# Pairing the last, half-height tile of CIN layers 1 and 2 with its neighbour, with per-tile partition counts, a full-width replicated load and a shifted ScalarE epilogue

A Trainium2 kernel in raw Bass, reviewed for correctness before it was run.

## The reference

~~~python
import numpy as np
import jax
import jax.numpy as jnp
def _softmax(x, axis=-1):
    return jax.nn.softmax(x, axis=axis)
def _gelu(x):
    return jax.nn.gelu(x, approximate=True)
def _silu(x):
    return jax.nn.silu(x)
def _sigmoid(x):
    return jax.nn.sigmoid(x)
def _layernorm(x, axis=-1, eps=1e-05):
    m = jnp.mean(x, axis=axis, keepdims=True)
    v = jnp.var(x, axis=axis, keepdims=True)
    return (x - m) / jnp.sqrt(v + eps)
def _scatter_add(tgt, idx, src, axis=0):
    return tgt.at[idx].add(src)
def _segment_sum(src, seg, n):
    return jax.ops.segment_sum(src, seg, n)
kernel_name = 'mk_dlrm_tower_d1_rec_r8_a2801a'
def setup_inputs(seed: int=0):
    np.random.seed(seed)
    _w = jnp.asarray
    def _rec_inputs():
        import jax
        import jax.numpy as jnp
        _tk = jax.random.key(seed)
        dense_ctx = jax.random.normal(jax.random.fold_in(_tk, 190), (512, 16), jnp.float32)
        ids = jnp.stack([jax.random.randint(jax.random.fold_in(_tk, 200 + f), (512,), 0, v, jnp.int32) for f, v in enumerate([1250, 1000, 125000, 1250, 1250, 125000, 125000, 125000, 125000, 1250, 1250, 12500, 12500, 1000, 1000, 12500, 1250, 1250, 12500, 12500, 12500, 1250, 12500, 125000, 125000, 1250, 125000, 1250, 12500, 1000, 125000, 125000, 12500, 1000, 125000, 1000, 1250, 1250, 12500])], axis=1)
        tbl_0 = 0.05 * jax.random.normal(jax.random.fold_in(_tk, 500 + 0), (1250, 16), jnp.float32)
        tbl_1 = 0.05 * jax.random.normal(jax.random.fold_in(_tk, 500 + 1), (1000, 16), jnp.float32)
        tbl_2 = 0.05 * jax.random.normal(jax.random.fold_in(_tk, 500 + 2), (125000, 16), jnp.float32)
        tbl_3 = 0.05 * jax.random.normal(jax.random.fold_in(_tk, 500 + 3), (1250, 16), jnp.float32)
        tbl_4 = 0.05 * jax.random.normal(jax.random.fold_in(_tk, 500 + 4), (1250, 16), jnp.float32)
        tbl_5 = 0.05 * jax.random.normal(jax.random.fold_in(_tk, 500 + 5), (125000, 16), jnp.float32)
        tbl_6 = 0.05 * jax.random.normal(jax.random.fold_in(_tk, 500 + 6), (125000, 16), jnp.float32)
        tbl_7 = 0.05 * jax.random.normal(jax.random.fold_in(_tk, 500 + 7), (125000, 16), jnp.float32)
        tbl_8 = 0.05 * jax.random.normal(jax.random.fold_in(_tk, 500 + 8), (125000, 16), jnp.float32)
        tbl_9 = 0.05 * jax.random.normal(jax.random.fold_in(_tk, 500 + 9), (1250, 16), jnp.float32)
        tbl_10 = 0.05 * jax.random.normal(jax.random.fold_in(_tk, 500 + 10), (1250, 16), jnp.float32)
        tbl_11 = 0.05 * jax.random.normal(jax.random.fold_in(_tk, 500 + 11), (12500, 16), jnp.float32)
        tbl_12 = 0.05 * jax.random.normal(jax.random.fold_in(_tk, 500 + 12), (12500, 16), jnp.float32)
        tbl_13 = 0.05 * jax.random.normal(jax.random.fold_in(_tk, 500 + 13), (1000, 16), jnp.float32)
        tbl_14 = 0.05 * jax.random.normal(jax.random.fold_in(_tk, 500 + 14), (1000, 16), jnp.float32)
        tbl_15 = 0.05 * jax.random.normal(jax.random.fold_in(_tk, 500 + 15), (12500, 16), jnp.float32)
        tbl_16 = 0.05 * jax.random.normal(jax.random.fold_in(_tk, 500 + 16), (1250, 16), jnp.float32)
        tbl_17 = 0.05 * jax.random.normal(jax.random.fold_in(_tk, 500 + 17), (1250, 16), jnp.float32)
        tbl_18 = 0.05 * jax.random.normal(jax.random.fold_in(_tk, 500 + 18), (12500, 16), jnp.float32)
        tbl_19 = 0.05 * jax.random.normal(jax.random.fold_in(_tk, 500 + 19), (12500, 16), jnp.float32)
        tbl_20 = 0.05 * jax.random.normal(jax.random.fold_in(_tk, 500 + 20), (12500, 16), jnp.float32)
        tbl_21 = 0.05 * jax.random.normal(jax.random.fold_in(_tk, 500 + 21), (1250, 16), jnp.float32)
        tbl_22 = 0.05 * jax.random.normal(jax.random.fold_in(_tk, 500 + 22), (12500, 16), jnp.float32)
        tbl_23 = 0.05 * jax.random.normal(jax.random.fold_in(_tk, 500 + 23), (125000, 16), jnp.float32)
        tbl_24 = 0.05 * jax.random.normal(jax.random.fold_in(_tk, 500 + 24), (125000, 16), jnp.float32)
        tbl_25 = 0.05 * jax.random.normal(jax.random.fold_in(_tk, 500 + 25), (1250, 16), jnp.float32)
        tbl_26 = 0.05 * jax.random.normal(jax.random.fold_in(_tk, 500 + 26), (125000, 16), jnp.float32)
        tbl_27 = 0.05 * jax.random.normal(jax.random.fold_in(_tk, 500 + 27), (1250, 16), jnp.float32)
        tbl_28 = 0.05 * jax.random.normal(jax.random.fold_in(_tk, 500 + 28), (12500, 16), jnp.float32)
        tbl_29 = 0.05 * jax.random.normal(jax.random.fold_in(_tk, 500 + 29), (1000, 16), jnp.float32)
        tbl_30 = 0.05 * jax.random.normal(jax.random.fold_in(_tk, 500 + 30), (125000, 16), jnp.float32)
        tbl_31 = 0.05 * jax.random.normal(jax.random.fold_in(_tk, 500 + 31), (125000, 16), jnp.float32)
        tbl_32 = 0.05 * jax.random.normal(jax.random.fold_in(_tk, 500 + 32), (12500, 16), jnp.float32)
        tbl_33 = 0.05 * jax.random.normal(jax.random.fold_in(_tk, 500 + 33), (1000, 16), jnp.float32)
        tbl_34 = 0.05 * jax.random.normal(jax.random.fold_in(_tk, 500 + 34), (125000, 16), jnp.float32)
        tbl_35 = 0.05 * jax.random.normal(jax.random.fold_in(_tk, 500 + 35), (1000, 16), jnp.float32)
        tbl_36 = 0.05 * jax.random.normal(jax.random.fold_in(_tk, 500 + 36), (1250, 16), jnp.float32)
        tbl_37 = 0.05 * jax.random.normal(jax.random.fold_in(_tk, 500 + 37), (1250, 16), jnp.float32)
        tbl_38 = 0.05 * jax.random.normal(jax.random.fold_in(_tk, 500 + 38), (12500, 16), jnp.float32)
        _rk = jax.random.fold_in(_tk, 7)
        W_top1 = 0.0606339 * jax.random.normal(jax.random.fold_in(_tk, 801), (272, 512), jnp.float32)
        W_top2 = 0.0441942 * jax.random.normal(jax.random.fold_in(_tk, 802), (512, 256), jnp.float32)
        W_top3 = 0.0625 * jax.random.normal(jax.random.fold_in(_tk, 803), (256, 1), jnp.float32)
        b_top1 = jnp.zeros((512,), jnp.float32)
        b_top2 = jnp.zeros((256,), jnp.float32)
        return (dense_ctx, ids, tbl_0, tbl_1, tbl_2, tbl_3, tbl_4, tbl_5, tbl_6, tbl_7, tbl_8, tbl_9, tbl_10, tbl_11, tbl_12, tbl_13, tbl_14, tbl_15, tbl_16, tbl_17, tbl_18, tbl_19, tbl_20, tbl_21, tbl_22, tbl_23, tbl_24, tbl_25, tbl_26, tbl_27, tbl_28, tbl_29, tbl_30, tbl_31, tbl_32, tbl_33, tbl_34, tbl_35, tbl_36, tbl_37, tbl_38, W_top1, b_top1, W_top2, b_top2, W_top3)
    dense_ctx, ids, tbl_0, tbl_1, tbl_2, tbl_3, tbl_4, tbl_5, tbl_6, tbl_7, tbl_8, tbl_9, tbl_10, tbl_11, tbl_12, tbl_13, tbl_14, tbl_15, tbl_16, tbl_17, tbl_18, tbl_19, tbl_20, tbl_21, tbl_22, tbl_23, tbl_24, tbl_25, tbl_26, tbl_27, tbl_28, tbl_29, tbl_30, tbl_31, tbl_32, tbl_33, tbl_34, tbl_35, tbl_36, tbl_37, tbl_38, W_top1, b_top1, W_top2, b_top2, W_top3 = _rec_inputs()
    def _L0_rec_setup():
        import jax, jax.numpy as jnp
        import numpy as np
        B, F0, D = (256, 39, 16)
        LAYER_SIZES = [128, 128, 128]
        key = jax.random.key(seed)
        ks = jax.random.split(key, 1 + 2 * len(LAYER_SIZES))
        inputs = jax.random.normal(ks[0], (B, F0, D), dtype=jnp.float32)
        out = {'inputs': inputs}
        field_nums = [F0]
        for i, size in enumerate(LAYER_SIZES):
            fk = field_nums[-1]
            fan_in = F0 * fk
            scale = np.sqrt(2.0 / (fan_in + size)).astype(np.float32)
            out[f'w{i}'] = jax.random.normal(ks[1 + 2 * i], (F0, fk, size), dtype=jnp.float32) * scale
            out[f'b{i}'] = jnp.zeros((size,), dtype=jnp.float32)
            field_nums.append(size // 2)
        return out
    _L0_rec_all = _L0_rec_setup()
    _L0_rec_in = {k: v for k, v in _L0_rec_all.items() if k in ('w0', 'w1', 'w2', 'b0', 'b1', 'b2')}
    del _L0_rec_all
    return {'dense_ctx': dense_ctx, 'ids': ids, 'tbl_0': tbl_0, 'tbl_1': tbl_1, 'tbl_2': tbl_2, 'tbl_3': tbl_3, 'tbl_4': tbl_4, 'tbl_5': tbl_5, 'tbl_6': tbl_6, 'tbl_7': tbl_7, 'tbl_8': tbl_8, 'tbl_9': tbl_9, 'tbl_10': tbl_10, 'tbl_11': tbl_11, 'tbl_12': tbl_12, 'tbl_13': tbl_13, 'tbl_14': tbl_14, 'tbl_15': tbl_15, 'tbl_16': tbl_16, 'tbl_17': tbl_17, 'tbl_18': tbl_18, 'tbl_19': tbl_19, 'tbl_20': tbl_20, 'tbl_21': tbl_21, 'tbl_22': tbl_22, 'tbl_23': tbl_23, 'tbl_24': tbl_24, 'tbl_25': tbl_25, 'tbl_26': tbl_26, 'tbl_27': tbl_27, 'tbl_28': tbl_28, 'tbl_29': tbl_29, 'tbl_30': tbl_30, 'tbl_31': tbl_31, 'tbl_32': tbl_32, 'tbl_33': tbl_33, 'tbl_34': tbl_34, 'tbl_35': tbl_35, 'tbl_36': tbl_36, 'tbl_37': tbl_37, 'tbl_38': tbl_38, 'W_top1': W_top1, 'b_top1': b_top1, 'W_top2': W_top2, 'b_top2': b_top2, 'W_top3': W_top3, 'L0_rec_w0': _L0_rec_in['w0'], 'L0_rec_w1': _L0_rec_in['w1'], 'L0_rec_w2': _L0_rec_in['w2'], 'L0_rec_b0': _L0_rec_in['b0'], 'L0_rec_b1': _L0_rec_in['b1'], 'L0_rec_b2': _L0_rec_in['b2']}
def reference(dense_ctx, ids, tbl_0, tbl_1, tbl_2, tbl_3, tbl_4, tbl_5, tbl_6, tbl_7, tbl_8, tbl_9, tbl_10, tbl_11, tbl_12, tbl_13, tbl_14, tbl_15, tbl_16, tbl_17, tbl_18, tbl_19, tbl_20, tbl_21, tbl_22, tbl_23, tbl_24, tbl_25, tbl_26, tbl_27, tbl_28, tbl_29, tbl_30, tbl_31, tbl_32, tbl_33, tbl_34, tbl_35, tbl_36, tbl_37, tbl_38, W_top1, b_top1, W_top2, b_top2, W_top3, L0_rec_w0, L0_rec_w1, L0_rec_w2, L0_rec_b0, L0_rec_b1, L0_rec_b2):
    import jax
    import jax.numpy as jnp
    def _L0_rec_ref(inputs, w0, w1, w2, b0, b1, b2):
        import jax, jax.numpy as jnp
        import numpy as np
        B, F0, D = (256, 39, 16)
        LAYER_SIZES = [128, 128, 128]
        x0 = inputs
        xk = inputs
        params = [(w0, b0), (w1, b1), (w2, b2)]
        n_layers = len(params)
        direct = []
        for idx, (W, b) in enumerate(params):
            z = jnp.einsum('bhd,bkd,hks->bsd', x0, xk, W) + b[None, :, None]
            z = jax.nn.relu(z)
            if idx != n_layers - 1:
                half = z.shape[1] // 2
                xk = z[:, :half, :]
                direct.append(z[:, half:, :])
            else:
                direct.append(z)
        logit = jnp.sum(jnp.concatenate(direct, axis=1), axis=-1)
        return logit
    e = jnp.stack([tbl_0[ids[:, 0]], tbl_1[ids[:, 1]], tbl_2[ids[:, 2]], tbl_3[ids[:, 3]], tbl_4[ids[:, 4]], tbl_5[ids[:, 5]], tbl_6[ids[:, 6]], tbl_7[ids[:, 7]], tbl_8[ids[:, 8]], tbl_9[ids[:, 9]], tbl_10[ids[:, 10]], tbl_11[ids[:, 11]], tbl_12[ids[:, 12]], tbl_13[ids[:, 13]], tbl_14[ids[:, 14]], tbl_15[ids[:, 15]], tbl_16[ids[:, 16]], tbl_17[ids[:, 17]], tbl_18[ids[:, 18]], tbl_19[ids[:, 19]], tbl_20[ids[:, 20]], tbl_21[ids[:, 21]], tbl_22[ids[:, 22]], tbl_23[ids[:, 23]], tbl_24[ids[:, 24]], tbl_25[ids[:, 25]], tbl_26[ids[:, 26]], tbl_27[ids[:, 27]], tbl_28[ids[:, 28]], tbl_29[ids[:, 29]], tbl_30[ids[:, 30]], tbl_31[ids[:, 31]], tbl_32[ids[:, 32]], tbl_33[ids[:, 33]], tbl_34[ids[:, 34]], tbl_35[ids[:, 35]], tbl_36[ids[:, 36]], tbl_37[ids[:, 37]], tbl_38[ids[:, 38]]], axis=1)
    z = _L0_rec_ref(e, L0_rec_w0, L0_rec_w1, L0_rec_w2, L0_rec_b0, L0_rec_b1, L0_rec_b2)
    z = z.reshape(z.shape[0], -1)
    h = jnp.concatenate([z, dense_ctx], axis=1)
    h = jnp.maximum(h @ W_top1 + b_top1, 0.0)
    h = jnp.maximum(h @ W_top2 + b_top2, 0.0)
    y = h @ W_top3
    return y
_drawn_inputs = setup_inputs
def setup_inputs(seed=0):
    import zlib
    import numpy as np
    out = dict(_drawn_inputs(seed))
    spreads = {'b_top1': (0.0, 2.0),
     'b_top2': (0.0, 2.0),
     'L0_rec_b0': (0.0, 0.345),
     'L0_rec_b1': (0.0, 0.572),
     'L0_rec_b2': (0.0, 0.8)}
    factors = {'tbl_0': 8.0,
     'tbl_1': 8.0,
     'tbl_2': 8.0,
     'tbl_3': 8.0,
     'tbl_4': 8.0,
     'tbl_5': 8.0,
     'tbl_6': 8.0,
     'tbl_7': 8.0,
     'tbl_8': 8.0,
     'tbl_9': 8.0,
     'tbl_10': 8.0,
     'tbl_11': 8.0,
     'tbl_12': 8.0,
     'tbl_13': 8.0,
     'tbl_14': 8.0,
     'tbl_15': 8.0,
     'tbl_16': 8.0,
     'tbl_17': 8.0,
     'tbl_18': 8.0,
     'tbl_19': 8.0,
     'tbl_20': 8.0,
     'tbl_21': 8.0,
     'tbl_22': 8.0,
     'tbl_23': 8.0,
     'tbl_24': 8.0,
     'tbl_25': 8.0,
     'tbl_26': 8.0,
     'tbl_27': 8.0,
     'tbl_28': 8.0,
     'tbl_29': 8.0,
     'tbl_30': 8.0,
     'tbl_31': 8.0,
     'tbl_32': 8.0,
     'tbl_33': 8.0,
     'tbl_34': 8.0,
     'tbl_35': 8.0,
     'tbl_36': 8.0,
     'tbl_37': 8.0,
     'tbl_38': 8.0,
     'L0_rec_w0': 8.0,
     'L0_rec_w1': 6.474,
     'L0_rec_w2': 4.746,
     'dense_ctx': 8.0}
    for name, (base, spread) in spreads.items():
        noise = np.random.default_rng([zlib.crc32(name.encode()), seed]).standard_normal(out[name].shape)
        drawn = base * np.exp(spread * noise) if base else spread * noise
        out[name] = jnp.asarray(drawn.astype(out[name].dtype))
    for name, factor in factors.items():
        out[name] = (out[name] * factor).astype(out[name].dtype)
    return out
~~~

## The kernel before

This version passed the check below.

~~~python
import numpy as np
import concourse.bass as bass
from concourse import mybir
from contextlib import ExitStack
B, F, D = 512, 39, 16
SIZES = [1250, 1000, 125000, 1250, 1250, 125000, 125000, 125000, 125000, 1250, 1250, 12500, 12500,
         1000, 1000, 12500, 1250, 1250, 12500, 12500, 12500, 1250, 12500, 125000, 125000, 1250,
         125000, 1250, 12500, 1000, 125000, 125000, 12500, 1000, 125000, 1000, 1250, 1250, 12500]
S, HALF = 128, 64
BC = 32
N = BC * D
C = B // BC
GR, GB = 3, 11
G0 = [0, GB, BC - GB]
GP = GR * F
SH = (F + 1) // 2
T0 = -(-SH // GR)
ROWS = F + SH - 1
T1 = -(-F // 2)
QT = T1 // 4
DENSE = 16
H1, H2 = 512, 256
WHOLE, LOW_DVE, LOW_POOL = "whole", "low part by VectorE", "low part by GpSimd"
LETTER = {"w": WHOLE, "d": LOW_DVE, "p": LOW_POOL}
KINDS = {1: "wpdpdpdpwww", 0: "ddww", 2: "wpdpdpdpwww"}
def groups_of(layer, tiles, partitions):
    found, t = [], 0
    for letter in KINDS[layer]:
        n = 2 if t + 1 < tiles and partitions[t] == partitions[t + 1] else 1
        if t + n == tiles - 1 and n == 2 and tiles % 2 == 0:
            n = 1
        found.append((layer, t, n, partitions[t], LETTER[letter]))
        t += n
    assert t == tiles
    return found
L1_GROUPS = groups_of(1, T1, [S] * (T1 - 1) + [HALF])
L0_GROUPS = groups_of(0, T0, [GP] * (T0 - 1) + [(SH - GR * (T0 - 1)) * F])
L2_GROUPS = groups_of(2, T1, [S] * (T1 - 1) + [HALF])
BODY = L1_GROUPS + L0_GROUPS + L2_GROUPS
N1, N0 = len(L1_GROUPS), len(L0_GROUPS)
LAYER0 = range(N1, N1 + N0)
SPLIT = [i for i, g in enumerate(BODY) if g[4] != WHOLE]
RING = 6
PART_RING = 4
TURN = -(-len(BODY) // RING) * RING
PART_TURN = -(-len(SPLIT) // PART_RING) * PART_RING
WHOLES = [i for i, g in enumerate(BODY) if g[4] == WHOLE]
WEIGHT_ORDER = [*LAYER0, *range(N1), *range(N1 + N0, len(BODY))]
LOW_LAG = 2
COUNTED = {
    "all": lambda g: True,
    "split": lambda g: g[4] != WHOLE,
    LOW_DVE: lambda g: g[4] == LOW_DVE,
    LOW_POOL: lambda g: g[4] == LOW_POOL,
}
def count(what, c, index):
    counts = COUNTED[what]
    in_layer0 = sum(counts(BODY[i]) for i in LAYER0)
    here = sum(counts(g) for g in BODY[:index + 1])
    if isinstance(c, int) and c == -1:
        return here - sum(counts(g) for g in L1_GROUPS)
    if isinstance(c, int) and c == C - 1 and index >= N1 + N0:
        here -= in_layer0
    return c * sum(counts(g) for g in BODY) + (in_layer0 + here)
def before_in_slot(c, position, ring, turn, members):
    back = 0
    while True:
        position -= ring
        if position < 0:
            position, back = position + turn, back + 1
        if position >= len(members):
            continue
        index = members[position]
        if isinstance(c, int):
            if c - back < -1:
                return None
            if c - back == -1 and index not in LAYER0:
                continue
            if c - back == C - 1 and index in LAYER0:
                continue
        return c - back, index
def dlrm_cin_kernel(nc, ids, base, tables, dense, w0a, w0b, b0, bx0, w1, b1, bx1, w2, b2,
                    wt1, bt1, wt2, bt2, wt3, out):
    fp32, fp32r, i32 = mybir.dt.float32, mybir.dt.float32r, mybir.dt.int32
    ALU, ACT, AX = mybir.AluOpType, mybir.ActivationFunctionType, mybir.AxisListType
    RELU = ACT.Relu
    ctx = ExitStack()
    with ctx:
        def sb(name, shape, dt=fp32):
            return ctx.enter_context(nc.sbuf_tensor(name, shape, dt))
        def bank(name):
            return ctx.enter_context(nc.psum_tensor(name, [128, N], fp32))
        def sem(name):
            return ctx.enter_context(nc.semaphore(name))
        x0_rows = nc.dram_tensor("x0_rows", [C, ROWS, N], fp32, kind="Internal")
        ids_sb = sb("ids_sb", [GP, C * GB], i32)
        base_sb = sb("base_sb", [GP, 1], i32)
        rows_sb = sb("rows_sb", [GP, GB], i32)
        fence = sb("fence", [1, 1], i32)
        gathered = sb("gathered", [GP, GB * D])
        x0_same = sb("x0_same", [GP, N])
        x0_shifted = sb("x0_shifted", [GP, T0, N])
        x0_rep = sb("x0_rep", [128, 2 * T1, N])
        products = sb("products", [128, RING, 2, N])
        high = sb("high", [128, PART_RING, 2, N], fp32r)
        low = sb("low", [128, PART_RING, 2, N], fp32r)
        w_whole = sb("w_whole", [128, len(BODY) - len(SPLIT), 2, S])
        w_high = sb("w_high", [128, len(SPLIT), 2, S], fp32r)
        w_low = sb("w_low", [128, len(SPLIT), 2, S], fp32r)
        b0_sb, bx0_sb = sb("b0_sb", [128, 1]), sb("bx0_sb", [128, 1])
        b1_sb, bx1_sb = sb("b1_sb", [128, 1]), sb("bx1_sb", [128, 1])
        b2_sb = sb("b2_sb", [128, 1])
        direct01 = sb("direct01", [128, N])
        direct2 = sb("direct2", [128, N])
        logit01 = sb("logit01", [128, B])
        logit2 = sb("logit2", [128, B])
        bt1_sb = sb("bt1_sb", [128, H1 // 128])
        bt2_sb = sb("bt2_sb", [128, H2 // 128])
        def staged(first, p, tiles):
            flat = x0_rep[0:p, T1:2 * T1, :].rearrange("p t n -> p (t n)")
            return flat[:, first * S:(first + tiles) * S].rearrange("p (t s) -> p t s", s=S)
        w0a_sb, w0b_sb, w0_sb = staged(0, GP, T0), staged(T0, GP, T0), staged(2 * T0, GP, T0)
        w1_sb, w2_sb = staged(3 * T0, 128, T1), staged(3 * T0 + T1, 128, T1)
        w_sb = [w0_sb, w1_sb, w2_sb]
        wt1_sb = x0_rep[:, 0:2, :]
        wt1d_sb = x0_rep[0:DENSE, 2, :]
        dense_sb = x0_rep[0:DENSE, 3, :]
        wt2_sb = x0_rep[:, 4:4 + H1 * H2 // (128 * N), :].rearrange("p a n -> p (a n)") \
            .rearrange("p (t m) -> p t m", m=H2)
        wt3_sb = x0_rep[:, 4 + H1 * H2 // (128 * N), 0:H2 // 128]
        hidden1 = products[:, 0:2, :, :].rearrange("p a b n -> p (a b) n")
        hidden2 = products[:, 2, :, :]
        y_sb = products[0:1, 3, 0, :]
        z = [bank("z0"), bank("z1"), bank("z2")]
        xk = [bank("xk0"), bank("xk1")]
        spare = [bank("spare0"), bank("spare1"), bank("spare2")]
        z_hidden1 = [spare[0], spare[1], spare[2], z[0]]
        z_hidden2 = [z[1], xk[0]]
        z_y = xk[1]
        ids_loaded = sem("ids_loaded")
        rows_made = sem("rows_made")
        gather_done = sem("gather_done")
        x0_written = sem("x0_written")
        w0_loaded = sem("w0_loaded")
        w0_added = sem("w0_added")
        w0_folded = sem("w0_folded")
        w1_loaded = sem("w1_loaded")
        w2_loaded = sem("w2_loaded")
        w_rounded = sem("w_rounded")
        w_copied = sem("w_copied")
        biases_loaded = sem("biases_loaded")
        top_loaded = sem("top_loaded")
        l0_loaded = sem("l0_loaded")
        rep_loaded = [sem(f"rep_loaded{q}") for q in range(4)]
        made = sem("made")
        rounded = sem("rounded")
        low_by = {LOW_DVE: sem("low_by_dve"), LOW_POOL: sem("low_by_pool")}
        used = sem("used")
        xk0_ready, xk1_ready = sem("xk0_ready"), sem("xk1_ready")
        direct0_ready, direct1_ready = sem("direct0_ready"), sem("direct1_ready")
        direct2_ready = sem("direct2_ready")
        logit01_ready, logit2_ready = sem("logit01_ready"), sem("logit2_ready")
        hidden1_done, hidden1_ready = sem("hidden1_done"), sem("hidden1_ready")
        hidden2_done, hidden2_ready = sem("hidden2_done"), sem("hidden2_ready")
        y_done, y_ready = sem("y_done"), sem("y_ready")
        stored = sem("stored")
        def part_slot(index):
            return SPLIT.index(index) % PART_RING
        def wait_slot(engine, c, index):
            before = before_in_slot(c, index, RING, TURN, range(len(BODY)))
            if before:
                kind = BODY[before[1]][4]
                engine.wait_ge(used if kind == WHOLE else low_by[kind],
                               count("all" if kind == WHOLE else kind, *before))
        def wait_part_slot(engine, c, index):
            before = before_in_slot(c, SPLIT.index(index), PART_RING, PART_TURN, SPLIT)
            if before:
                engine.wait_ge(used, count("all", *before))
        def low_part(engine, ops, c, index):
            _, _, n, p, kind = BODY[index]
            wait_part_slot(engine, c, index)
            engine.wait_ge(rounded, count("split", c, index))
            slot = part_slot(index)
            ops.tensor_tensor(low[0:p, slot, 0:n, :], products[0:p, index % RING, 0:n, :],
                              high[0:p, slot, 0:n, :].bitcast(fp32), ALU.subtract).then_inc(low_by[kind], 1)
        block = ctx.enter_context(nc.Block())
        WRITES = 2 * GR
        L0_LOADS = 2 * GR
        @block.sync
        def _(sp):
            def load_layer0(c):
                for r in range(GR):
                    n = T0 if GR * (T0 - 1) + r < SH else T0 - 1
                    sp.dma_start(x0_same[r * F:(r + 1) * F, :],
                                 x0_rows[bass.ds(c, 1), 0:F, :].rearrange("a k n -> (a k) n")).then_inc(l0_loaded, 16)
                    src = x0_rows[bass.ds(c, 1), r:r + F, :].rearrange("a k n -> (a k) n").unsqueeze(1)
                    src = bass.AP(src.tensor, src.offset, [[N, F], [GR * N, n], [1, N]])
                    sp.dma_start(x0_shifted[r * F:(r + 1) * F, 0:n, :], src).then_inc(l0_loaded, 16)
            def load_replicated(c, half):
                for q in range(4):
                    for e in range(2):
                        n = QT if 2 * (QT * (q + 1) - 1) + e < F else QT - 1
                        src = x0_rows[bass.ds(c, 1), 2 * QT * q + e:2 * QT * q + e + 1, :]
                        src = bass.AP(src.tensor, src.offset, [[0, HALF], [2 * N, n], [1, N]])
                        sp.dma_start(x0_rep[e * HALF:(e + 1) * HALF, bass.ds(half * T1 + QT * q, n), :],
                                     src).then_inc(rep_loaded[q], 16)
            def write_x0(c):
                for first, last in ((0, F), (F, ROWS)):
                    for g in range(GR):
                        skip = max(0, (G0[g - 1] + GB if g else 0) - G0[g])
                        cols = slice((G0[g] + skip) * D, (G0[g] + GB) * D)
                        sp.dma_start(x0_rows[bass.ds(c, 1), first:last, cols].rearrange("a k n -> (a k) n"),
                                     gathered[g * F:g * F + last - first, skip * D:GB * D]).then_inc(x0_written, 16)
            sp.dma_start(ids_sb[:, :], ids).then_inc(ids_loaded, 16)
            sp.dma_start(base_sb[:, :], base).then_inc(ids_loaded, 16)
            sp.dma_start(w0a_sb, w0a).then_inc(w0_loaded, 16)
            sp.dma_start(w0b_sb, w0b).then_inc(w0_loaded, 16)
            for c in range(2):
                sp.wait_ge(gather_done, 16 * GB * (c + 1))
                write_x0(c)
                sp.wait_ge(x0_written, 16 * WRITES * (c + 1))
                if c:
                    sp.wait_ge(made, count("all", c - 2, N1 + N0 - 1))
                load_layer0(c)
                if c:
                    sp.wait_ge(w_copied, len(BODY))
                    for q in range(4):
                        sp.wait_ge(rep_loaded[q], 32 * c)
                load_replicated(c, c)
            with sp.Fori(1, C // 2) as pair:
                for half in range(2):
                    c = pair * 2 + half
                    for q in range(4):
                        sp.wait_ge(rep_loaded[q], 32 * c)
                    sp.wait_ge(gather_done, 16 * GB * (c + 1))
                    write_x0(c)
                    sp.wait_ge(x0_written, 16 * WRITES * (c + 1))
                    sp.wait_ge(made, count("all", c - 2, N1 + N0 - 1))
                    load_layer0(c)
                    sp.wait_ge(made, count("all", c - 2, len(BODY) - 1))
                    load_replicated(c, half)
            sp.wait_ge(made, count("all", C - 2, len(BODY) - 1))
            sp.dma_start(dense_sb, dense).then_inc(top_loaded, 16)
            sp.dma_start(wt1_sb, wt1[0:256, :].rearrange("(t p) m -> p t m", p=128)).then_inc(top_loaded, 16)
            sp.dma_start(wt1d_sb, wt1[256:256 + DENSE, :]).then_inc(top_loaded, 16)
            sp.dma_start(wt2_sb, wt2.rearrange("(t p) m -> p t m", p=128)).then_inc(top_loaded, 16)
            sp.dma_start(wt3_sb, wt3).then_inc(top_loaded, 16)
            sp.wait_ge(y_ready, 1)
            sp.dma_start(out.rearrange("b a -> a b"), y_sb).then_inc(stored, 16)
            sp.wait_ge(stored, 16)
        @block.gpsimd
        def _(pool):
            def make_rows(c, first=False):
                if not first:
                    pool.wait_ge(gather_done, 16 * GB * c)
                    pool.wait_ge(x0_written, 16 * WRITES * c)
                nc.gpsimd.tensor_tensor(rows_sb[:, :], ids_sb[:, bass.ds(c * GB, GB)],
                                        base_sb[:, 0:1].broadcast_to([GP, GB]), ALU.add).then_inc(rows_made, 1)
            def gather(j):
                pool.indirect_dma_start(out=gathered[:, j * D:(j + 1) * D], out_offset=None, in_=tables,
                                        in_offset=bass.IndirectOffsetOnAxis(ap=rows_sb[:, j:j + 1], axis=0)) \
                    .then_inc(gather_done, 16)
            def body(c, gathers=True):
                last = isinstance(c, int) and c == C - 1
                mine = [i for i, g in enumerate(BODY) if g[4] == LOW_POOL and not (last and i in LAYER0)]
                if gathers:
                    make_rows(c + 2)
                sent = 0
                for n, index in enumerate(mine):
                    if gathers and n == 0:
                        pool.wait_ge(rows_made, c + 3)
                    low_part(pool, nc.gpsimd, c, index)
                    if gathers:
                        for j in range(sent, GB * (n + 1) // len(mine)):
                            gather(j)
                        sent = GB * (n + 1) // len(mine)
            pool.wait_ge(ids_loaded, 32)
            for c in range(2):
                make_rows(c, first=(c == 0))
                pool.wait_ge(rows_made, c + 1)
                for j in range(GB):
                    gather(j)
            for index in LAYER0:
                if BODY[index][4] == LOW_POOL:
                    low_part(pool, nc.gpsimd, -1, index)
            body(0)
            with pool.Fori(1, C - 2) as c:
                body(c)
            body(C - 2, gathers=False)
            body(C - 1, gathers=False)
        @block.vector
        def _(dve):
            def multiply(c, index):
                layer, t, n, p, _ = BODY[index]
                if layer == 0:
                    rep, row = x0_shifted[0:p, t:t + n, :], x0_same[0:p, :]
                else:
                    rep, row = x0_rep[0:p, bass.ds(c % 2 * T1 + t, n), :], xk[layer - 1][0:p, :]
                nc.vector.tensor_tensor(products[0:p, index % RING, 0:n, :], rep,
                                        row.unsqueeze(1).broadcast_to([p, n, N]), ALU.mult).then_inc(made, 1)
            def logits01(c):
                dve.wait_ge(direct1_ready, c + 1)
                nc.vector.tensor_reduce(logit01[:, bass.ds(c * BC, BC)],
                                        direct01[:, :].rearrange("s (b d) -> s b d", d=D),
                                        axis=AX.X, op=ALU.add).then_inc(logit01_ready, 1)
            def logits2(c):
                dve.wait_ge(direct2_ready, c + 1)
                nc.vector.tensor_reduce(logit2[:, bass.ds(c * BC, BC)],
                                        direct2[:, :].rearrange("s (b d) -> s b d", d=D),
                                        axis=AX.X, op=ALU.add).then_inc(logit2_ready, 1)
            def body(c, indices):
                late = []
                for index in indices:
                    layer, t, n, _, kind = BODY[index]
                    if layer == 1:
                        if t == 0:
                            dve.wait_ge(xk0_ready, c + 1)
                        for q in {t // QT, (t + n - 1) // QT}:
                            dve.wait_ge(rep_loaded[q], 32 * (c + 1))
                    if layer == 0 and t == 0:
                        dve.wait_ge(l0_loaded, 16 * L0_LOADS * (c + 2))
                    if layer == 2 and t == 0:
                        dve.wait_ge(xk1_ready, c + 1)
                    wait_slot(dve, c, index)
                    multiply(c, index)
                    if kind == LOW_DVE:
                        late.append(index)
                    while late and late[0] <= index - LOW_LAG:
                        low_part(dve, nc.vector, c, late.pop(0))
                    if index == 4 and not (isinstance(c, int) and c == 0):
                        logits2(c - 1)
                    if index == N1 + N0 + 4:
                        logits01(c)
                for index in late:
                    low_part(dve, nc.vector, c, index)
            everything = range(len(BODY))
            dve.wait_ge(w0_loaded, 32)
            nc.vector.tensor_tensor(w0_sb, w0a_sb, w0b_sb, ALU.add).then_inc(w0_added, 1)
            dve.wait_ge(w0_added, 1)
            nc.vector.tensor_copy(w0_sb[0:F, 0, :], w0a_sb[0:F, 0, :]).then_inc(w0_folded, 1)
            dve.wait_ge(w0_folded, 1)
            for n_taken, index in enumerate(WEIGHT_ORDER):
                layer, t, n, p, kind = BODY[index]
                if index == 0:
                    dve.wait_ge(w1_loaded, 32)
                if index == N1 + N0:
                    dve.wait_ge(w2_loaded, 32)
                if kind == WHOLE:
                    nc.vector.tensor_copy(w_whole[0:p, WHOLES.index(index), 0:n, :],
                                          w_sb[layer][0:p, t:t + n, :]).then_inc(w_copied, 1)
                else:
                    at = SPLIT.index(index)
                    dve.wait_ge(w_rounded, sum(BODY[i][4] != WHOLE for i in WEIGHT_ORDER[:n_taken + 1]))
                    nc.vector.tensor_tensor(w_low[0:p, at, 0:n, :], w_sb[layer][0:p, t:t + n, :],
                                            w_high[0:p, at, 0:n, :].bitcast(fp32),
                                            ALU.subtract).then_inc(w_copied, 1)
            body(-1, LAYER0)
            body(0, everything)
            with dve.Fori(1, C - 1) as c:
                body(c, everything)
            body(C - 1, [i for i in everything if i not in LAYER0])
            logits2(C - 1)
        @block.tensor
        def _(pe):
            tiles = [T0, T1, T1]
            def contract(c, index):
                layer, t, n, p, kind = BODY[index]
                slot, out = index % RING, z[layer][:, :]
                if kind == WHOLE:
                    at = WHOLES.index(index)
                    pe.wait_ge(made, count("all", c, index))
                    for i in range(n):
                        mm = nc.tensor.matmul(out, w_whole[0:p, at, i, :], products[0:p, slot, i, :],
                                              start=(t + i == 0), stop=(t + i == tiles[layer] - 1))
                else:
                    at, part = SPLIT.index(index), part_slot(index)
                    pe.wait_ge(rounded, count("split", c, index))
                    for i in range(n):
                        nc.tensor.matmul(out, w_high[0:p, at, i, :], high[0:p, part, i, :],
                                         start=(t + i == 0), stop=False)
                        nc.tensor.matmul(out, w_low[0:p, at, i, :], high[0:p, part, i, :], start=False, stop=False)
                    pe.wait_ge(low_by[kind], count(kind, c, index))
                    for i in range(n):
                        mm = nc.tensor.matmul(out, w_high[0:p, at, i, :], low[0:p, part, i, :],
                                              start=False, stop=(t + i == tiles[layer] - 1))
                mm.then_inc(used, 1)
            def body(c, indices):
                first = isinstance(c, int) and c == 0
                for index in indices:
                    layer, t = BODY[index][:2]
                    if t == 0 and layer == 0 and not (isinstance(c, int) and c < 0):
                        pe.wait_ge(direct0_ready, c + 1)
                    if t == 0 and layer == 1 and not first:
                        pe.wait_ge(direct1_ready, c)
                    if t == 0 and layer == 2 and not first:
                        pe.wait_ge(direct2_ready, c)
                    contract(c, index)
            everything = range(len(BODY))
            pe.wait_ge(w_copied, len(BODY))
            body(-1, LAYER0)
            body(0, everything)
            with pe.Fori(1, C - 1) as c:
                body(c, everything)
            body(C - 1, [i for i in everything if i not in LAYER0])
            pe.wait_ge(top_loaded, 16 * 5)
            pe.wait_ge(logit01_ready, C)
            for m in range(H1 // 128):
                cols = slice(m * 128, (m + 1) * 128)
                nc.tensor.matmul(z_hidden1[m][:, :], wt1d_sb[:, cols], dense_sb, start=True, stop=False)
                nc.tensor.matmul(z_hidden1[m][:, :], wt1_sb[:, 0, cols], logit01[:, :], start=False, stop=False)
            pe.wait_ge(logit2_ready, C)
            for m in range(H1 // 128):
                cols = slice(m * 128, (m + 1) * 128)
                nc.tensor.matmul(z_hidden1[m][:, :], wt1_sb[:, 1, cols], logit2[:, :],
                                 start=False, stop=True).then_inc(hidden1_done, 1)
            for k in range(H1 // 128):
                pe.wait_ge(hidden1_ready, k + 1)
                for m in range(H2 // 128):
                    mm = nc.tensor.matmul(z_hidden2[m][:, :], wt2_sb[:, k, m * 128:(m + 1) * 128], hidden1[:, k, :],
                                          start=(k == 0), stop=(k == H1 // 128 - 1))
                    if k == H1 // 128 - 1:
                        mm.then_inc(hidden2_done, 1)
            for k in range(H2 // 128):
                pe.wait_ge(hidden2_ready, k + 1)
                mm = nc.tensor.matmul(z_y[0:1, :], wt3_sb[:, k:k + 1], hidden2[:, k, :],
                                      start=(k == 0), stop=(k == H2 // 128 - 1))
            mm.then_inc(y_done, 1)
        @block.scalar
        def _(act):
            act.dma_start(b0_sb[:, :], b0).then_inc(biases_loaded, 16)
            act.dma_start(bx0_sb[:, :], bx0).then_inc(biases_loaded, 16)
            act.dma_start(b1_sb[:, :], b1).then_inc(biases_loaded, 16)
            act.dma_start(bx1_sb[:, :], bx1).then_inc(biases_loaded, 16)
            act.dma_start(b2_sb[:, :], b2).then_inc(biases_loaded, 16)
            for staging, w, loaded in ((w1_sb, w1, w1_loaded), (w2_sb, w2, w2_loaded)):
                full = (T1 - 1) * S
                rows = w.rearrange("h k s -> (h k) s")
                act.dma_start(staging[:, 0:T1 - 1, :], rows[0:full, :].rearrange("(t p) s -> p t s", p=S)) \
                    .then_inc(loaded, 16)
                act.dma_start(staging[0:HALF, T1 - 1, :], rows[full:full + HALF, :]).then_inc(loaded, 16)
            act.dma_start(bt1_sb[:, :], bt1).then_inc(biases_loaded, 16)
            act.dma_start(bt2_sb[:, :], bt2).then_inc(biases_loaded, 16)
            def relu(out, in_, bias):
                return nc.scalar.activation(out, in_, RELU, bias=bias)
            def round_high(c, index):
                _, _, n, p, _ = BODY[index]
                slot = part_slot(index)
                wait_part_slot(act, c, index)
                act.wait_ge(made, count("all", c, index))
                nc.scalar.activation(high[0:p, slot, 0:n, :], products[0:p, index % RING, 0:n, :],
                                     ACT.Copy).then_inc(rounded, 1)
            def after_layer0(c):
                act.wait_ge(used, count("all", c, N1 + N0 - 1))
                relu(xk[0][HALF:S, :], z[0][HALF:S, :], bx0_sb[HALF:S, :])
                relu(xk[0][0:HALF, :], z[0][HALF:S, :], bx0_sb[HALF:S, :]).then_inc(xk0_ready, 1)
                if not (isinstance(c, int) and c < 0):
                    act.wait_ge(logit01_ready, c + 1)
                relu(direct01[0:HALF, :], z[0][0:HALF, :], b0_sb[0:HALF, :]).then_inc(direct0_ready, 1)
            def after_layer1(c):
                act.wait_ge(used, count("all", c, N1 - 1))
                relu(xk[1][0:HALF, :], z[1][0:HALF, :], bx1_sb[0:HALF, :])
                relu(xk[1][HALF:S, :], z[1][0:HALF, :], bx1_sb[0:HALF, :]).then_inc(xk1_ready, 1)
                relu(direct01[HALF:S, :], z[1][HALF:S, :], b1_sb[HALF:S, :]).then_inc(direct1_ready, 1)
            def after_layer2(c, first=False):
                act.wait_ge(used, count("all", c, len(BODY) - 1))
                if not first:
                    act.wait_ge(logit2_ready, c)
                relu(direct2[:, :], z[2][:, :], b2_sb[:, :]).then_inc(direct2_ready, 1)
            def body(c):
                first, last = isinstance(c, int) and c == 0, isinstance(c, int) and c == C - 1
                for index in range(len(BODY)):
                    if index == 3 and not first:
                        after_layer2(c - 1, first=isinstance(c, int) and c == 1)
                    if index == N1 + 1:
                        after_layer1(c)
                    if index == N1 + N0 + 3 and not last:
                        after_layer0(c)
                    if index in SPLIT and not (last and index in LAYER0):
                        round_high(c, index)
            for n_taken, index in enumerate(WEIGHT_ORDER):
                layer, t, n, p, kind = BODY[index]
                if index == N1:
                    act.wait_ge(w0_folded, 1)
                if index == 0:
                    act.wait_ge(w1_loaded, 32)
                if index == N1 + N0:
                    act.wait_ge(w2_loaded, 32)
                if kind != WHOLE:
                    nc.scalar.activation(w_high[0:p, SPLIT.index(index), 0:n, :],
                                         w_sb[layer][0:p, t:t + n, :], ACT.Copy).then_inc(w_rounded, 1)
            act.wait_ge(biases_loaded, 16 * 7)
            for index in LAYER0:
                if index in SPLIT:
                    round_high(-1, index)
            after_layer0(-1)
            body(0)
            body(1)
            with act.Fori(2, C - 1) as c:
                body(c)
            body(C - 1)
            after_layer2(C - 1)
            for m in range(H1 // 128):
                act.wait_ge(hidden1_done, m + 1)
                relu(hidden1[:, m, :], z_hidden1[m][:, :], bt1_sb[:, m:m + 1]).then_inc(hidden1_ready, 1)
            for m in range(H2 // 128):
                act.wait_ge(hidden2_done, m + 1)
                relu(hidden2[:, m, :], z_hidden2[m][:, :], bt2_sb[:, m:m + 1]).then_inc(hidden2_ready, 1)
            act.wait_ge(y_done, 1)
            nc.scalar.activation(y_sb, z_y[0:1, :], ACT.Copy).then_inc(y_ready, 1)
def kernel(**inputs):
    import numpy as _np
    import concourse.bacc as _bacc
    from concourse import mybir as _mybir
    from concourse.bass_utils import run_bass_kernel_spmd as _run
    a = {k: _np.asarray(v) for k, v in inputs.items()}
    batch = (_np.arange(C)[None, :, None] * BC + _np.asarray(G0)[:, None, None] + _np.arange(GB)[None, None, :])
    ids = a["ids"][batch]
    ids = ids.transpose(0, 3, 1, 2).reshape(GP, C * GB)
    starts = _np.concatenate([[0], _np.cumsum(SIZES)[:-1]]).astype(_np.int32)
    base = _np.tile(starts, GR).reshape(GP, 1)
    tables = _np.concatenate([a[f"tbl_{f}"] for f in range(F)], axis=0)
    shift = _np.arange(T0)[None, None, :] * GR + _np.arange(GR)[:, None, None]
    k = _np.broadcast_to(_np.arange(F)[None, :, None], (GR, F, T0))
    other = (k + shift) % F
    order = _np.concatenate([_np.arange(HALF, S), _np.arange(HALF)])
    w0 = a["L0_rec_w0"][:, :, order]
    b0, b1 = a["L0_rec_b0"][order], a["L0_rec_b1"]
    arrays = {
        "ids": ids, "base": base, "tables": tables, "dense": a["dense_ctx"].T,
        "w0a": w0[k, other].reshape(GP, T0, S), "w0b": w0[other, k].reshape(GP, T0, S),
        "b0": b0.reshape(S, 1), "bx0": _np.tile(b0[HALF:], 2).reshape(S, 1),
        "w1": a["L0_rec_w1"], "b1": b1.reshape(S, 1), "bx1": _np.tile(b1[:HALF], 2).reshape(S, 1),
        "w2": a["L0_rec_w2"], "b2": a["L0_rec_b2"].reshape(S, 1),
        "wt1": a["W_top1"], "bt1": a["b_top1"].reshape(H1 // 128, 128).T,
        "wt2": a["W_top2"], "bt2": a["b_top2"].reshape(H2 // 128, 128).T,
        "wt3": a["W_top3"].reshape(H2 // 128, 128).T,
    }
    nc = _bacc.Bacc("TRN2", target_bir_lowering=False, num_devices=1)
    sent, args = {}, []
    for name, v in arrays.items():
        v = _np.ascontiguousarray(v)
        sent[f"in_{name}"] = v
        args.append(nc.dram_tensor(f"in_{name}", v.shape, _mybir.dt.from_np(v.dtype), kind="ExternalInput").ap())
    args.append(nc.dram_tensor("out_y", (B, 1), _mybir.dt.float32, kind="ExternalOutput").ap())
    dlrm_cin_kernel(nc, *args)
    return _run(nc, [sent], core_ids=[0]).results[0]["out_y"]
~~~

## The change

Layers 1 and 2 each have 20 tiles, the last only 64 partitions high, so the old grouping spent two single-tile groups at the end. The change makes ten groups of two per layer. The elementwise engines process each group at its first tile's partition count, and the matmuls use each tile's own count. The replicated load now fills the upper half of tile 19 with the wrapped row 39, so the wider multiply has data there. The layer-1 epilogue moves one group later on ScalarE, after both layer-0 roundings.

~~~diff
--- before.py
+++ after.py
@@ -21,16 +21,14 @@
 DENSE = 16
 H1, H2 = 512, 256
 WHOLE, LOW_DVE, LOW_POOL = "whole", "low part by VectorE", "low part by GpSimd"
 LETTER = {"w": WHOLE, "d": LOW_DVE, "p": LOW_POOL}
-KINDS = {1: "wpdpdpdpwww", 0: "ddww", 2: "wpdpdpdpwww"}
+KINDS = {1: "wpdpdpdpww", 0: "ddww", 2: "wpdpdpdpww"}
 def groups_of(layer, tiles, partitions):
     found, t = [], 0
     for letter in KINDS[layer]:
-        n = 2 if t + 1 < tiles and partitions[t] == partitions[t + 1] else 1
-        if t + n == tiles - 1 and n == 2 and tiles % 2 == 0:
-            n = 1
-        found.append((layer, t, n, partitions[t], LETTER[letter]))
+        n = min(2, tiles - t)
+        found.append((layer, t, n, partitions[t:t + n], LETTER[letter]))
         t += n
     assert t == tiles
     return found
 L1_GROUPS = groups_of(1, T1, [S] * (T1 - 1) + [HALF])
@@ -176,9 +174,9 @@
             before = before_in_slot(c, SPLIT.index(index), PART_RING, PART_TURN, SPLIT)
             if before:
                 engine.wait_ge(used, count("all", *before))
         def low_part(engine, ops, c, index):
-            _, _, n, p, kind = BODY[index]
+            _, _, n, (p, *_), kind = BODY[index]
             wait_part_slot(engine, c, index)
             engine.wait_ge(rounded, count("split", c, index))
             slot = part_slot(index)
             ops.tensor_tensor(low[0:p, slot, 0:n, :], products[0:p, index % RING, 0:n, :],
@@ -198,12 +196,11 @@
                     sp.dma_start(x0_shifted[r * F:(r + 1) * F, 0:n, :], src).then_inc(l0_loaded, 16)
             def load_replicated(c, half):
                 for q in range(4):
                     for e in range(2):
-                        n = QT if 2 * (QT * (q + 1) - 1) + e < F else QT - 1
                         src = x0_rows[bass.ds(c, 1), 2 * QT * q + e:2 * QT * q + e + 1, :]
-                        src = bass.AP(src.tensor, src.offset, [[0, HALF], [2 * N, n], [1, N]])
-                        sp.dma_start(x0_rep[e * HALF:(e + 1) * HALF, bass.ds(half * T1 + QT * q, n), :],
+                        src = bass.AP(src.tensor, src.offset, [[0, HALF], [2 * N, QT], [1, N]])
+                        sp.dma_start(x0_rep[e * HALF:(e + 1) * HALF, bass.ds(half * T1 + QT * q, QT), :],
                                      src).then_inc(rep_loaded[q], 16)
             def write_x0(c):
                 for first, last in ((0, F), (F, ROWS)):
                     for g in range(GR):
@@ -290,9 +287,9 @@
             body(C - 1, gathers=False)
         @block.vector
         def _(dve):
             def multiply(c, index):
-                layer, t, n, p, _ = BODY[index]
+                layer, t, n, (p, *_), _ = BODY[index]
                 if layer == 0:
                     rep, row = x0_shifted[0:p, t:t + n, :], x0_same[0:p, :]
                 else:
                     rep, row = x0_rep[0:p, bass.ds(c % 2 * T1 + t, n), :], xk[layer - 1][0:p, :]
@@ -339,9 +336,9 @@
             dve.wait_ge(w0_added, 1)
             nc.vector.tensor_copy(w0_sb[0:F, 0, :], w0a_sb[0:F, 0, :]).then_inc(w0_folded, 1)
             dve.wait_ge(w0_folded, 1)
             for n_taken, index in enumerate(WEIGHT_ORDER):
-                layer, t, n, p, kind = BODY[index]
+                layer, t, n, (p, *_), kind = BODY[index]
                 if index == 0:
                     dve.wait_ge(w1_loaded, 32)
                 if index == N1 + N0:
                     dve.wait_ge(w2_loaded, 32)
@@ -363,25 +360,25 @@
         @block.tensor
         def _(pe):
             tiles = [T0, T1, T1]
             def contract(c, index):
-                layer, t, n, p, kind = BODY[index]
+                layer, t, n, partitions, kind = BODY[index]
                 slot, out = index % RING, z[layer][:, :]
                 if kind == WHOLE:
                     at = WHOLES.index(index)
                     pe.wait_ge(made, count("all", c, index))
-                    for i in range(n):
+                    for i, p in enumerate(partitions):
                         mm = nc.tensor.matmul(out, w_whole[0:p, at, i, :], products[0:p, slot, i, :],
                                               start=(t + i == 0), stop=(t + i == tiles[layer] - 1))
                 else:
                     at, part = SPLIT.index(index), part_slot(index)
                     pe.wait_ge(rounded, count("split", c, index))
-                    for i in range(n):
+                    for i, p in enumerate(partitions):
                         nc.tensor.matmul(out, w_high[0:p, at, i, :], high[0:p, part, i, :],
                                          start=(t + i == 0), stop=False)
                         nc.tensor.matmul(out, w_low[0:p, at, i, :], high[0:p, part, i, :], start=False, stop=False)
                     pe.wait_ge(low_by[kind], count(kind, c, index))
-                    for i in range(n):
+                    for i, p in enumerate(partitions):
                         mm = nc.tensor.matmul(out, w_high[0:p, at, i, :], low[0:p, part, i, :],
                                               start=False, stop=(t + i == tiles[layer] - 1))
                 mm.then_inc(used, 1)
             def body(c, indices):
@@ -442,9 +439,9 @@
             act.dma_start(bt2_sb[:, :], bt2).then_inc(biases_loaded, 16)
             def relu(out, in_, bias):
                 return nc.scalar.activation(out, in_, RELU, bias=bias)
             def round_high(c, index):
-                _, _, n, p, _ = BODY[index]
+                _, _, n, (p, *_), _ = BODY[index]
                 slot = part_slot(index)
                 wait_part_slot(act, c, index)
                 act.wait_ge(made, count("all", c, index))
                 nc.scalar.activation(high[0:p, slot, 0:n, :], products[0:p, index % RING, 0:n, :],
@@ -470,16 +467,16 @@
                 first, last = isinstance(c, int) and c == 0, isinstance(c, int) and c == C - 1
                 for index in range(len(BODY)):
                     if index == 3 and not first:
                         after_layer2(c - 1, first=isinstance(c, int) and c == 1)
-                    if index == N1 + 1:
+                    if index == N1 + 2:
                         after_layer1(c)
                     if index == N1 + N0 + 3 and not last:
                         after_layer0(c)
                     if index in SPLIT and not (last and index in LAYER0):
                         round_high(c, index)
             for n_taken, index in enumerate(WEIGHT_ORDER):
-                layer, t, n, p, kind = BODY[index]
+                layer, t, n, (p, *_), kind = BODY[index]
                 if index == N1:
                     act.wait_ge(w0_folded, 1)
                 if index == 0:
                     act.wait_ge(w1_loaded, 32)
~~~

## The check

The check is the build for the chip, then a run in the instruction-level simulator with its race detector on. The run must end, and the outputs must be finite and agree with the reference within bounds. The ways it can end:

A. it passes
B. a data race: two accesses to the same memory (SBUF, PSUM or DRAM) that nothing orders, a PSUM bank conflict among them
C. a semaphore race: a wait that different increments can meet, or an increment or clear that is not ordered with a wait and can change what the wait sees
D. deadlock or hang: instructions wait on each other for ever, whether the build finds the cycle, the simulator stops, or the run times out
E. NaN or inf turns up in an output or on the way
F. wrong values: finite, but they differ from the reference by more than the check allows
G. a read of memory that was never written or still holds another tile's data, or an access out of bounds
H. the build refuses the kernel: no space, an operand or instruction that the hardware rules do not allow, or a check of the builder such as low-precision accumulation
I. the chip stops the program with an error

## The review, before the run

**Groups and counts.** `BODY` shrinks from 26 groups to 24: layer 1 is 0..9, layer 0 is 10..13, layer 2 is 14..23. `SPLIT` keeps 16 members and `WHOLES` has 8. `TURN` becomes 24, an exact multiple of `RING`. `w_copied` rises once per entry of `WEIGHT_ORDER`, 24 in all, and both waiters use `len(BODY)`.

**Product ring.** The previous user of a slot is six groups back. Group 14 waits `used` for 8, 16 waits VectorE's low part of 10, and 20 waits `used` for 14. Group 0 of the next trip waits the low part of 18. At the start, group 0 finds (-1, 12) with `used` 3 and group 4 finds (-1, 10) with low count 1. At c = C-1 the layer-0 entries are skipped and the `used` counts after them subtract four. Safe.

**Part ring.** It still has 16 positions over 4 slots, and `PART_TURN` is 16. Each `high` slot is rewritten only after `used`, which follows the low part. Safe.

**Deadlock through the moved epilogue.** ScalarE now rounds 10 and 11, then runs `after_layer1(c)`, which waits `used` through 9. Rounding 11 needs `made` 11, whose slot needs GpSimd's low part of 5. Nothing there needs `xk1_ready`; VectorE first waits for that at 14. At 17, `after_layer0` waits for `logits01(c)`, which VectorE reaches at 18 needing only `rounded` through 16. No cycle.

**PSUM.** `xk[1]` is rewritten after `used` through 9 of trip c, so after every layer-2 multiply of trip c-1. `z[1]` is guarded by `direct1_ready`. `direct01[HALF:S]` is guarded by the earlier `logit01_ready` wait in `after_layer0(c-1)`. Safe.

**Replicated load.** For q = 3, e = 1 the rows are 31, 33, 35, 37, 39. `x0_rows` has 58 rows, and `write_x0` fills row 39 before the `x0_written` wait. Thus `x0_rep[64:128, 19]` is finite and in bounds, and the wider multiply is sound. `xk` is written on all 128 partitions.

**Contraction.** For the last group `partitions` is `[128, 64]`. The second matmul takes `w_whole[0:64, at, 1, :]` and `products[0:64, slot, 1, :]`, with stop at tile 19. The arithmetic is right and no extra rows enter the sum.

**Weight staging: the least trusted place.** The weight copy unpacks `layer, t, n, (p, *_), kind = BODY[index]`. For groups 9 and 23 this gives t = 18, n = 2, p = 128. Both are `WHOLE`, so VectorE runs `nc.vector.tensor_copy(w_whole[0:p, WHOLES.index(index), 0:n, :], w_sb[layer][0:p, t:t + n, :])` over partitions 0..127 of tiles 18 and 19.

The loader was not widened. `act.dma_start(staging[0:HALF, T1 - 1, :], rows[full:full + HALF, :])` fills only partitions 0..63 of tile 19. There are 39 × 64 = 2496 weight rows, and 19 × 128 + 64 uses them all.

Nothing else has written that area. The staging lies in the second half of `x0_rep`, with w1 at units 21..40 and w2 at 41..60. The `w0` areas end at unit 20, and the first `load_replicated` into that half waits for `w_copied`. Partitions 64..127 of units 40 and 60 are therefore unwritten when the copy reads them. The old code read this tile in its own group with p = 64.

The copied rows are never multiplied, so the final output would be finite and correct if the run got that far. But VectorE reads 64 × 128 never-written fp32 values per layer, which hold the simulator's NaN fill, to copy them into `w_whole`. A simulator that checks instruction operands or results stops there, at group 9 during weight preparation. The doubt is whether this is reported as an uninitialised read or as a NaN on the way, and whether an unused NaN is tolerated.

Chances: A 0.19, B 0.02, C 0.01, D 0.02, E 0.35, F 0.01, G 0.38, H 0.01, I 0.01.

Forecast: G

## The result

The version read memory that it had not written, or went out of bounds.

~~~text
RuntimeError: Attempt to read data for sbuf tensor x0_rep (id: 13) accessed memory that's partially uninitialized
~~~

## The repair

A later version passed the same check. Against the failing version:

~~~diff
--- before.py
+++ after.py
@@ -339,9 +339,9 @@
             for n_taken, index in enumerate(WEIGHT_ORDER):
                 layer, t, n, (p, *_), kind = BODY[index]
                 if index == 0:
-                    dve.wait_ge(w1_loaded, 32)
+                    dve.wait_ge(w1_loaded, 48)
                 if index == N1 + N0:
-                    dve.wait_ge(w2_loaded, 32)
+                    dve.wait_ge(w2_loaded, 48)
                 if kind == WHOLE:
                     nc.vector.tensor_copy(w_whole[0:p, WHOLES.index(index), 0:n, :],
                                           w_sb[layer][0:p, t:t + n, :]).then_inc(w_copied, 1)
@@ -434,7 +434,9 @@
                 rows = w.rearrange("h k s -> (h k) s")
                 act.dma_start(staging[:, 0:T1 - 1, :], rows[0:full, :].rearrange("(t p) s -> p t s", p=S)) \
                     .then_inc(loaded, 16)
-                act.dma_start(staging[0:HALF, T1 - 1, :], rows[full:full + HALF, :]).then_inc(loaded, 16)
+                for e in range(2):
+                    act.dma_start(staging[e * HALF:(e + 1) * HALF, T1 - 1, :],
+                                  rows[full:full + HALF, :]).then_inc(loaded, 16)
             act.dma_start(bt1_sb[:, :], bt1).then_inc(biases_loaded, 16)
             act.dma_start(bt2_sb[:, :], bt2).then_inc(biases_loaded, 16)
             def relu(out, in_, bias):
@@ -479,9 +481,9 @@
                 if index == N1:
                     act.wait_ge(w0_folded, 1)
                 if index == 0:
-                    act.wait_ge(w1_loaded, 32)
+                    act.wait_ge(w1_loaded, 48)
                 if index == N1 + N0:
-                    act.wait_ge(w2_loaded, 32)
+                    act.wait_ge(w2_loaded, 48)
                 if kind != WHOLE:
                     nc.scalar.activation(w_high[0:p, SPLIT.index(index), 0:n, :],
                                          w_sb[layer][0:p, t:t + n, :], ACT.Copy).then_inc(w_rounded, 1)
~~~

## Which parts matter

Each of these was run through the same check:

- only the part of the repair at lines 342 to 344 (from `dve.wait_ge(w1_loaded, 32)`) of the failing version: deadlocked ("DeadlockException: Deadlock detected! / simulate(): machine quiescent with 22 timeline(s) still parked — deadlock: /   core 0 I-1138: parked on SemWait { wait: SyncWait { sync_type: semaphore, id: 110, ant_name: Some("w_copied"), wait_mode: sem_ge_imm, wait_value: Some(24), wait_reg: None }, receive_overhead_ns: 12 }")
- only the part of the repair at lines 437 to 437 (from `act.dma_start(staging[0:HALF, T1 - 1, :], rows[full:full + HALF, :]).t`) of the failing version: failed with a semaphore race ("SemaphoreRace: Activation (I-1730) waits for semaphore $107 w1_loaded >= 32, which can be met by Activation (I-1718) (incremented it to 16), Activation (I-1719) (incremented it to 32) and also by Activation (I-1719) (incremented it to 32), Activation (I-1720) (incremented it to 48): on hardware the wait may pass after either.")
- only the part of the repair at lines 482 to 484 (from `act.wait_ge(w1_loaded, 32)`) of the failing version: deadlocked ("DeadlockException: Deadlock detected! / simulate(): machine quiescent with 29 timeline(s) still parked — deadlock: /   core 0 I-1138: parked on SemWait { wait: SyncWait { sync_type: semaphore, id: 110, ant_name: Some("w_copied"), wait_mode: sem_ge_imm, wait_value: Some(24), wait_reg: None }, receive_overhead_ns: 12 }")
- the repair without its part at lines 342 to 344 (from `dve.wait_ge(w1_loaded, 32)`) of the failing version: failed with a semaphore race ("SemaphoreRace: DVE (I-643) waits for semaphore $107 w1_loaded >= 32, which can be met by Activation (I-1718) (incremented it to 16), Activation (I-1719) (incremented it to 32) and also by Activation (I-1719) (incremented it to 32), Activation (I-1720) (incremented it to 48): on hardware the wait may pass after either.")
- the repair without its part at lines 437 to 437 (from `act.dma_start(staging[0:HALF, T1 - 1, :], rows[full:full + HALF, :]).t`) of the failing version: deadlocked ("DeadlockException: Deadlock detected! / simulate(): machine quiescent with 29 timeline(s) still parked — deadlock: /   core 0 I-1138: parked on SemWait { wait: SyncWait { sync_type: semaphore, id: 110, ant_name: Some("w_copied"), wait_mode: sem_ge_imm, wait_value: Some(24), wait_reg: None }, receive_overhead_ns: 12 }")
- the repair without its part at lines 482 to 484 (from `act.wait_ge(w1_loaded, 32)`) of the failing version: failed with a semaphore race ("SemaphoreRace: Activation (I-1730) waits for semaphore $107 w1_loaded >= 32, which can be met by Activation (I-1718) (incremented it to 16), Activation (I-1719) (incremented it to 32) and also by Activation (I-1719) (incremented it to 32), Activation (I-1720) (incremented it to 48): on hardware the wait may pass after either.")

## Why

**The fault.** The new grouping puts the last two tiles of layers 1 and 2 into one group. For groups 9 and 23 it stores t = 18, n = 2 and partitions `[128, 64]`. The weight preparation then unpacks only the first count, in `layer, t, n, (p, *_), kind = BODY[index]`, so p is 128 for both tiles.

Both groups are `WHOLE`. VectorE therefore runs `nc.vector.tensor_copy(w_whole[0:p, WHOLES.index(index), 0:n, :],` with source `w_sb[layer][0:p, t:t + n, :]`, on 128 partitions of tiles 18 and 19.

The loader still wrote only the lower half of tile 19: `act.dma_start(staging[0:HALF, T1 - 1, :], rows[full:full + HALF, :])`. There are 39 × 64 = 2496 weight rows, and 19 × 128 + 64 uses them all. Partitions 64 to 127 of that tile receive nothing.

`w_sb[1]` and `w_sb[2]` are views of `x0_rep`, made by `staged`. That is why the message names `x0_rep` and not a weight buffer. The instruction reads 128 × 256 values per layer, of which 64 × 128 were never written, which fits "partially uninitialized". The message names no instruction. In `WEIGHT_ORDER` group 9 comes before group 23 on VectorE, so by code order the layer 1 copy is met first. The old code gave tile 19 a group of its own with p = 64, so it never read the upper half.

**The repair.** The loop `for e in range(2):` loads the same 64 rows into both halves of tile 19, for w1 and w2 alike. Every byte that the copy reads is then written. Each layer now has three loads, so its semaphore ends at 48. All four waits move from 32 to 48.

The runs of parts show that the load and the raised waits, on each engine, are all needed:

- The load alone fails with a semaphore race. A wait for 32 out of 48 can be met by different pairs of the three loads.
- The load with only ScalarE's waits raised fails with that race on VectorE. With only VectorE's waits raised it fails on ScalarE.
- Raised waits without the load deadlock, because only 32 ever arrives.

The deadlocks also fit the code order. If only VectorE's waits are raised, VectorE stops at `dve.wait_ge(w1_loaded, 48)` before group 0, after four copies. If ScalarE's are raised alone, ScalarE stops before rounding group 1. VectorE then copies group 0 and waits for `w_rounded` before its copy of group 1. In neither case does `w_copied` reach 24, the value of the parked wait that is printed, and VectorE never comes to the bad read.

**Cure or silence.** The load defines the bytes, so the read is legitimate. The values are filler: the matmul takes `w_whole[0:p, at, i, :]` with p = 64 for tile 19, so the upper half never enters a sum. Copying tile 18 and tile 19 separately, each at its own partition count, should serve as well, with `w_copied` counted to match (not run).

**Not settled.** The w1 and w2 waits were always changed together, so no run tests either layer alone. The grouping, the wider replicated load and the moved `after_layer1` are unchanged in the passing version, so none of them is by itself a fault that this check sees.

## On a chip

Probably no harm to the result: the copy would carry whatever SBUF held into partitions 64 to 127 of the tile's weights, and the matmul for that tile reads only 64 partitions. This rests on the code alone; no run on a chip is shown.

## The review in hindsight

The review was right. The deciding step was to compare the copy's extent, t = 18, n = 2 and p = 128, with what the loader fills in tile 19, and then to check that nothing else had written that part of `x0_rep`. It named the buffer and the copy, and showed that the unwritten rows it copies are never multiplied.

Its one weakness is the spread of chances. E stood at 0.35 beside G at 0.38, and A at 0.19, although the review had itself established a plain read of never-written SBUF by VectorE. The tool reported the read itself, so G deserved a clear lead over E.

The suspicions it closed, in the rings, the epilogue order, PSUM and the replicated load, are consistent with the later pass, which leaves all of that code as it was.

## What to carry to other kernels

When tiles of different heights are merged into one instruction at the larger height, list every reader of the merged extent and compare each with its loader. Here the activation data was widened and the weight staging was not. Data that no matmul uses must still be written before a VectorE copy reads it, or this check stops the run. When a load is added to a semaphore, recheck every wait on it, on every engine: where nothing orders the loads against the wait or against each other, a wait below their new total can be met by different loads and is a semaphore race, and a wait above what arrives is a deadlock.
